# A change to a kernel

A Trainium2 kernel in Tile. Each change is traced through the code before it is run; then its result is given, and at the end why.

## The inputs

From the reference program:

~~~python
kernel_name = 'mk_gnn_resnorm_d1_gnn_r8_3df9fb'
_drawn_inputs = setup_inputs
def setup_inputs(seed: int=0):
    np.random.seed(seed)
    _w = jnp.asarray
    def _rec_inputs():
        import jax
        import jax.numpy as jnp
        _gk = jax.random.key(seed)
        x = -0.0006008 + 1.001 * jax.random.normal(jax.random.fold_in(_gk, 1), (6250, 128), jnp.float32)
        src = jax.random.randint(jax.random.fold_in(_gk, 2), (100000,), 0, 6250, jnp.int32)
        dst = jax.random.randint(jax.random.fold_in(_gk, 3), (100000,), 0, 6250, jnp.int32)
        _o = jnp.argsort(dst, stable=True)
        src = src[_o]
        dst = dst[_o]
        edge_attr_128 = 0.000167468 + 1.0002 * jax.random.normal(jax.random.fold_in(_gk, 11), (100000, 128), jnp.float32)
        return (x, src, dst, edge_attr_128)
    x, src, dst, edge_attr_128 = _rec_inputs()
    def _L0_gnn_setup():
        import jax, jax.numpy as jnp
        import numpy as np
        N_NODES = 2500
        N_EDGES = 40000
        D = 128
        LN_EPS = 1e-05
        key = jax.random.key(seed)
        k1, k2, k3, k4 = jax.random.split(key, 4)
        x = jax.random.normal(k1, (N_NODES, D), dtype=jnp.float32)
        edge_index = jax.random.randint(k2, (2, N_EDGES), 0, N_NODES, dtype=jnp.int64)
        edge_attr = jax.random.normal(k3, (N_EDGES, D), dtype=jnp.float32)
        W = jax.random.normal(k4, (3 * D, D), dtype=jnp.float32) / np.sqrt(3 * D)
        b = jnp.zeros((D,), dtype=jnp.float32)
        gamma = jnp.ones((D,), dtype=jnp.float32)
        beta = jnp.zeros((D,), dtype=jnp.float32)
        return {'x': x, 'edge_index': edge_index, 'edge_attr': edge_attr, 'W': W, 'b': b, 'gamma': gamma, 'beta': beta}
    _L0_gnn_all = _L0_gnn_setup()
    _L0_gnn_in = {k: v for k, v in _L0_gnn_all.items() if k in ('W', 'b', 'gamma', 'beta')}
    del _L0_gnn_all
    return {'x': x, 'src': src, 'dst': dst, 'edge_attr_128': edge_attr_128, 'L0_gnn_W': _L0_gnn_in['W'], 'L0_gnn_b': _L0_gnn_in['b'], 'L0_gnn_gamma': _L0_gnn_in['gamma'], 'L0_gnn_beta': _L0_gnn_in['beta']}
def setup_inputs(seed=0):
    import zlib
    import numpy as np
    out = dict(_drawn_inputs(seed))
    spreads = {'L0_gnn_b': (0.0, 0.1), 'L0_gnn_gamma': (1.0, 0.2), 'L0_gnn_beta': (0.0, 0.1)}
    factors = {}
    for name, (base, spread) in spreads.items():
        noise = np.random.default_rng([zlib.crc32(name.encode()), seed]).standard_normal(out[name].shape)
        drawn = base * np.exp(spread * noise) if base else spread * noise
        out[name] = jnp.asarray(drawn.astype(out[name].dtype))
    for name, factor in factors.items():
        out[name] = (out[name] * factor).astype(out[name].dtype)
    return out
~~~

## The kernel

This version passes the check below. Parts that the changes do not touch are left out, as marked.

~~~python
from contextlib import ExitStack
import concourse.bass as bass
import concourse.tile as tile
from concourse import mybir
from concourse._compat import with_exitstack
from concourse.masks import make_identity
F32 = mybir.dt.float32
BF16 = mybir.dt.bfloat16
I32 = mybir.dt.int32
AF = mybir.ActivationFunctionType
ALU = mybir.AluOpType
AX = mybir.AxisListType
P = 128
D = 128
LN_EPS = 1e-5
N = 6250
E = 100000
TILES = 782
LAST = E - (TILES - 1) * P
NB, BN = 50, 125
RUN = 8
# ... lines 22 to 37 stand in the diff
BIG = 1.0e4
def first_tiles():
    out = [0]
    for n, _, _, _ in SPLITS:
        out.append(out[-1] + n)
    assert out[-1] == TILES
    return out
def dram_ap(t, offset, ap):
    return bass.AP(tensor=t.tensor, offset=t.offset + offset, ap=ap)
def col_bc(t, n):
    return t.unsqueeze(2).to_broadcast([t.shape[0], t.shape[1], n])
def row_bc(t, n):
    return t.unsqueeze(1).to_broadcast([t.shape[0], n, t.shape[1]])
def flat(t):
    return t.rearrange("p t d -> p (t d)")
def fast_path(ctx, tc, io, bad_d):
    nc = tc.nc
    first_tile = first_tiles()
    const = ctx.enter_context(tc.tile_pool(name="const", bufs=1))
    dram = ctx.enter_context(tc.tile_pool(name="dram", bufs=1, space=bass.MemoryType.DRAM))
    psum = ctx.enter_context(tc.tile_pool(name="psum", bufs=1, space=bass.MemoryType.PSUM))
    xb_d = [dram.tile([3, hi - lo, D], BF16, name=f"xb_d{k}") for k, (lo, hi) in enumerate(TABLES)]
    drel_d = dram.tile([PIECES, PT * P], BF16, name="drel_d")
    sorted_d = [dram.tile([NB * k * P + n * P, ROW], F32, name=f"sorted{s}")
                for s, (n, k, _, _) in enumerate(SPLITS)]
    tabs = ctx.enter_context(tc.tile_pool(name="tabs", bufs=1))
    place_pool = ctx.enter_context(tc.tile_pool(name="place", bufs=1))
    edge = ctx.enter_context(tc.tile_pool(name="edge", bufs=2))
    early = ExitStack()
    setup = early.enter_context(tc.tile_pool(name="setup", bufs=1))
    proj_pool = early.enter_context(tc.tile_pool(name="proj", bufs=2))
    xT_of = {}
    def load_x(g, k):
        xT = proj_pool.tile([P, XG * P], F32, name="xT", bufs=4)
        n = min(XG * P, (NPAD if k == 0 else TABLES[-1][1]) - g * XG * P)
# ... lines 73 to 93 stand in the diff
    nc.gpsimd.iota(iota_i, pattern=[[1, P]], base=0, channel_multiplier=0)
    part_i = const.tile([P, 1], I32, name="part_i")
    nc.gpsimd.iota(part_i, pattern=[[1, 1]], base=0, channel_multiplier=1)
    ident = const.tile([P, P], F32, name="ident")
    make_identity(nc, ident)
    spare_i = setup.tile([P, TMAX], I32, name="spare_i")
    nc.gpsimd.iota(spare_i, pattern=[[P, TMAX]], base=0, channel_multiplier=1)
    eps = const.tile([P, 1], F32, name="eps")
    nc.vector.memset(eps, LN_EPS)
# ... lines 103 to 128 stand in the diff
    def clear(s, p0, n, queue):
        _, k, f, _ = SPLITS[s]
        parts = 2 * (k * P - f) // RUN
        return queue.dma_start(
            dram_ap(sorted_d[s], 2 * (p0 * k * P + f) * ROW,
                    [[RUN * ROW, parts], [2 * k * P * ROW, n], [1, RUN * ROW]]),
            row_bc(flat(empty[:parts, :, :]), n))
    sgn = const.tile([P, D], F32, name="sgn")
# ... lines 137 to 140 left out
    def signs():
        nc.vector.tensor_scalar(sgn, gamma_bc, 0.0, 2.0, op0=ALU.is_ge, op1=ALU.mult)
        nc.vector.tensor_scalar(sgn, sgn, -1.0, None, op0=ALU.add)
    def weights(j0, j1):
        nc.vector.tensor_reduce(wsum[:, j0:j1], w3[:, j0:j1, :], axis=AX.X, op=ALU.add)
        nc.vector.tensor_scalar(wmean[:, j0:j1], wsum[:, j0:j1], 1.0 / D, None, op0=ALU.mult)
        for j in range(j0, j1):
            nc.vector.scalar_tensor_tensor(w[:, j, :], w3[:, j, :], wmean[:, j:j + 1], sgn,
                                           op0=ALU.subtract, op1=ALU.mult)
    def biases():
        nc.vector.tensor_reduce(wsum[:, 3:4], b_bc.unsqueeze(1), axis=AX.X, op=ALU.add)
        nc.vector.tensor_scalar(wmean[:, 3:4], wsum[:, 3:4], 1.0 / D, None, op0=ALU.mult)
        nc.vector.scalar_tensor_tensor(bias, b_bc, wmean[:, 3:4], sgn, op0=ALU.subtract,
                                       op1=ALU.mult)
    bkt = const.tile([P, TILES], F32, name="bkt")
    bkt_h = const.tile([P, TILES], BF16, name="bkt_h")
    sloc = const.tile([P, TILES], F32, name="sloc")
    src_f = setup.tile([P, TILES], F32, name="src_f")
    def source_blocks(t0, t1):
        c = slice(t0, t1)
        nc.vector.tensor_copy(src_f[:, c], src_i[:, c])
        nc.vector.tensor_scalar(sloc[:, c], src_f[:, c], 0.5, 1.0 / NB, op0=ALU.add, op1=ALU.mult)
        nc.vector.tensor_scalar(sloc[:, c], sloc[:, c], -0.5, MAGIC, op0=ALU.add, op1=ALU.add)
        nc.vector.tensor_scalar(sloc[:, c], sloc[:, c], -MAGIC, None, op0=ALU.add)
        nc.vector.scalar_tensor_tensor(bkt[:, c], sloc[:, c], -float(NB), src_f[:, c],
                                       op0=ALU.mult, op1=ALU.add)
        nc.vector.tensor_copy(bkt_h[:, c], bkt[:, c])
        nc.vector.tensor_scalar(src_f[:, c], bkt[:, c], 0.5, -0.25, op0=ALU.mult, op1=ALU.add)
        nc.vector.tensor_scalar(src_f[:, c], src_f[:, c], MAGIC, None, op0=ALU.add)
        nc.vector.tensor_scalar(src_f[:, c], src_f[:, c], -MAGIC, None, op0=ALU.add)
        for s, (_, k, _, _) in enumerate(SPLITS):
            u0, u1 = max(t0, first_tile[s]), min(t1, first_tile[s + 1])
            if u0 < u1:
                nc.vector.scalar_tensor_tensor(bkt[:, u0:u1], src_f[:, u0:u1],
                                               2.0 * k * P - 2.0, bkt[:, u0:u1],
                                               op0=ALU.mult, op1=ALU.add)
# ... lines 177 to 192 stand in the diff
        nc.vector.tensor_reduce(ends[:, :, 1], dst_f, axis=AX.X, op=ALU.max)
        for h in range(2):
            nc.vector.tensor_scalar(ends[:, h, :], ends[:, h, :], dst_f[:, h, 0:1], None,
                                    op0=ALU.subtract)
        nc.vector.tensor_scalar(ends[:, :, 0], ends[:, :, 0], 0.0, None, op0=ALU.is_lt)
        nc.vector.tensor_scalar(ends[:, :, 1], ends[:, :, 1], WN - 0.5, None, op0=ALU.is_gt)
        for h in range(2):
            nc.vector.tensor_tensor(bad[:HALF, h:h + 1], ends[:, h, 0:1], ends[:, h, 1:2],
                                    op=ALU.add)
# ... lines 202 to 208 stand in the diff
            nc.vector.tensor_scalar(base_t[:, q0:q1], base_f[:, q0:q1], float(lo), float(hi - WN),
                                    op0=ALU.max, op1=ALU.min)
            nc.vector.tensor_scalar(base_c[:, q0:q1], base_t[:, q0:q1], -float(lo), None,
                                    op0=ALU.add)
    def check_bases():
        nc.vector.tensor_tensor(base_t, base_t, base_f, op=ALU.not_equal)
        nc.vector.tensor_reduce(bad[0:1, 3:4], base_t.unsqueeze(1), axis=AX.X, op=ALU.add)
# ... lines 216 to 248 stand in the diff
                if lo <= n0 < hi:
# ... lines 250 to 255 stand in the diff
        nc.vector.memset(r, -1.0)
    def places(s, t0, T):
        cap = SPLITS[s][1] * P
        oh = place_pool.tile([P, NB, TMAX], BF16, name="oh")
        sc = place_pool.tile([P, NB, TMAX], BF16, name="sc")
        far = place_pool.tile([P, NB, TMAX], F32, name="far")
        oh_v, sc_v, far_v = [
# ... lines 263 to 278 stand in the diff
        yield
        nc.vector.tensor_tensor(at, room[s], ps[:, 0:NB], op=ALU.add)
# ... lines 281 to 286 stand in the diff
        for k, (wt, v) in enumerate(((ident_h, sc_v), (ident, far_v))):
            for b in range(0, NB, PG):
                g = min(PG, NB - b)
                nc.tensor.matmul(sums[:, :g * T], wt, flat(v[:, b:b + g, :]),
                                 start=(k == 0 and b == 0), stop=(k == 1 and b + PG >= NB),
                                 skip_group_check=True)
        yield
        pos_t = place_pool.tile([P, TMAX], F32, name="pos")
        pos = pos_t[:, :T]
        nc.vector.tensor_reduce(pos, sums[:, :PG * T].rearrange("p (g t) -> p t g", g=PG),
                                axis=AX.X, op=ALU.add)
        place = place_pool.tile([P, TMAX], F32, name="place")
        nc.vector.scalar_tensor_tensor(place[:, :T], pos, 2.0, bkt[:, t0:t0 + T],
                                       op0=ALU.mult, op1=ALU.add)
        over = place_pool.tile([P, TMAX], F32, name="over")
        nc.vector.tensor_scalar(over[:, :T], pos, cap - 0.5, None, op0=ALU.is_gt)
        other = place_pool.tile([P, TMAX], F32, name="other")
        nc.vector.scalar_tensor_tensor(other[:, :T], spare[:, :T],
                                       float(NB * cap + (t0 - first_tile[s]) * P),
                                       place[:, :T], op0=ALU.add, op1=ALU.subtract)
# ... lines 307 to 312 stand in the diff
            n = place_pool.tile([P, NB], F32, name="n_edges")
            nc.vector.tensor_scalar(n, r, 1.0, None, op0=ALU.add)
            lo = place_pool.tile([P, NB], F32, name="lo")
            nc.vector.tensor_scalar(lo, n, float(f), None, op0=ALU.is_lt)
            nc.vector.scalar_tensor_tensor(lo, n, float(k * P), lo, op0=ALU.is_gt, op1=ALU.add)
            red = place_pool.tile([P, 1], F32, name="red")
            nc.vector.tensor_reduce(red, lo.unsqueeze(1), axis=AX.X, op=ALU.max)
            nc.vector.tensor_tensor(bad[:, 2:3], bad[:, 2:3], red, op=ALU.add)
    HS, DG = 8, 3
    hs_all = [const.tile([P, PT, ROW], F32, name=f"hs{i}") for i in range(HS)]
# ... lines 323 to 344 stand in the diff
        win = edge.tile([P, D], BF16, name="win", bufs=6)
        i = nc.sync.dma_start(win[:3 * WN, :], xb_d[k][:, bass.ds(base, WN), :])
        held["win", q] = win
        return i
    def edge_hot(q):
        if q >= PIECES:
            return
        m = min(PT, TILES - q * PT)
        c0 = q % DG * PT * P
        oh = edge.tile([P, PT * P], BF16, name="ohd", bufs=3)
        nc.vector.tensor_scalar(oh[:, :m * P], held[q // DG][1][:, c0:c0 + m * P], part_w, None,
                                op0=ALU.is_equal)
        held["oh", q] = oh
    def edges(s, q):
        t0 = q * PT
        m = min(PT, TILES - t0)
        c0 = q % DG * PT * P
        eT = held[q // DG][0][:, c0:c0 + m * P]
        oh, win = held.pop(("oh", q)), held.pop(("win", q))
        hs = hs_all[q % HS]
        hp = psum.tile([P, PT, P], F32, name="hp", bufs=2)
        for j in range(m):
            at = slice(j * P, (j + 1) * P)
            nc.tensor.matmul(hp[:, j, :], eT[:, at], w[:, 2, :], start=True, stop=False)
            nc.tensor.matmul(hp[:, j, :], oh[:3 * WN, at], win[:3 * WN, :],
                             start=False, stop=True)
        evict = nc.scalar.copy(hs[:, :m, 0:D], hp[:, :m, :])
        evicts[q] = evict
        with tc.issue_after(evict.ins):
            nc.scalar.copy(hs[:, :m, D], sloc[:, t0:t0 + m])
        for j in range(m):
            t = t0 + j
            parts = P if t < TILES - 1 else LAST
            i = nc.gpsimd.indirect_dma_start(
                out=sorted_d[s][:, :],
                out_offset=bass.IndirectOffsetOnAxis(ap=place_i[:parts, t:t + 1], axis=0),
                in_=hs[:parts, j, :], in_offset=None,
# ... lines 382 to 387 stand in the diff
        late["blk"] = ctx.enter_context(tc.tile_pool(name="blk", bufs=2))
        late["fin"] = ctx.enter_context(tc.tile_pool(name="fin", bufs=2))
    KMAX = max(k for _, k, _, _ in SPLITS)
    MS = 3
    msg_all = [const.tile([P, KMAX, ACW], F32, name=f"msg{i}") for i in range(MS)]
    for m_ in msg_all:
        nc.gpsimd.memset(m_[:, :, D:ACW], 1.0)
    cut = const.tile([P, D], F32, name="cut")
    g2 = const.tile([P, D], F32, name="g2")
    beta2 = const.tile([P, D], F32, name="beta2")
    def cuts():
        t = const.tile([P, D], F32, name="tmp_g")
        nc.vector.tensor_tensor(g2, gamma_bc, sgn, op=ALU.mult)
        nc.vector.tensor_scalar(t, g2, 1.0e-30, None, op0=ALU.max)
        nc.vector.reciprocal(t, t)
        nc.vector.tensor_tensor(t, t, beta_bc, op=ALU.mult)
        nc.vector.tensor_scalar(t, t, -1.0, BIG, op0=ALU.mult, op1=ALU.min)
        nc.vector.tensor_scalar(cut, t, -BIG, None, op0=ALU.max)
        nc.vector.tensor_scalar(t, t, BIG, None, op0=ALU.is_lt)
        nc.vector.tensor_tensor(g2, g2, t, op=ALU.mult)
        nc.vector.tensor_tensor(beta2, beta_bc, t, op=ALU.mult)
    class Block:
        made = 0
        def __init__(self, s, b):
            self.s, self.b, self.k = s, b, SPLITS[s][1]
# ... lines 413 to 423 stand in the diff
                            [[2 * k * ROW, P], [1, 2 * k * ROW]]))
                late["pair"] = pair
            pair = late["pair"]
            self.hl = bass.AP(tensor=pair.tensor, offset=pair.offset + self.b % 2 * ROW,
                              ap=[list(pair.ap[0]), [2 * ROW, k], [1, ROW]])
            self.ohe = blk.tile([P, KMAX, P], F32, name="ohe", bufs=3)
            nc.vector.tensor_tensor(self.ohe[:, :k, :],
                                    self.hl[:, :, D:D + 1].to_broadcast([P, k, P]),
# ... lines 432 to 438 stand in the diff
        def middle(self):
# ... lines 440 to 456 stand in the diff
            std = blk.tile([P, KMAX], F32, name="std")
            nc.scalar.activation(std[:, :k], ss[:, :k], AF.Sqrt, bias=eps, scale=1.0 / D)
            rstd = blk.tile([P, KMAX], F32, name="rstd")
            nc.vector.reciprocal(rstd[:, :k], std[:, :k])
            for (j0, m), sel in zip(self.groups(), sels):
                for j in range(m):
                    nc.vector.scalar_tensor_tensor(self.msg[:, j0 + j, 0:D], sel[:, j, :],
                                                   rstd[:, j0 + j:j0 + j + 1], cut,
                                                   op0=ALU.mult, op1=ALU.max)
        def end(self):
            k, b = self.k, self.b
            pa = psum.tile([P, 512], F32, name="pa")
# ... lines 469 to 473 left out
            else:
                nc.vector.tensor_tensor(acc[:, b, :], acc[:, b, :], pa[:, :ACW], op=ALU.add)
    FG = 5
    def finish(b0):
        fin = late["fin"]
        xs = fin.tile([P, FG, D], F32, name="xs")
        nc.sync.dma_start(flat(xs), io["xblk"][:, b0 * D:(b0 + FG) * D])
        y = fin.tile([P, FG, D], F32, name="y")
        nc.vector.tensor_tensor(y, acc[:, b0:b0 + FG, 0:D], row_bc(g2, FG), op=ALU.mult)
        nc.vector.tensor_tensor(y, y, xs, op=ALU.add)
        st = fin.tile([P, FG, 6], F32, name="fst")
        mv = fin.tile([P, FG, 2], F32, name="fmv")
        for j in range(FG):
            nc.vector.scalar_tensor_tensor(y[:, j, :], beta2, acc[:, b0 + j, D:D + 1], y[:, j, :],
                                           op0=ALU.mult, op1=ALU.add)
            nc.vector.bn_stats(st[:, j, :], y[:, j, :])
            nc.vector.bn_aggr(mv[:, j, :], st[:, j, :])
        std = fin.tile([P, FG], F32, name="fstd")
        nc.scalar.activation(std, mv[:, :, 1], AF.Sqrt, bias=eps)
        rstd = fin.tile([P, FG], F32, name="frstd")
        nc.vector.reciprocal(rstd, std)
        for j in range(FG):
            nc.vector.tensor_scalar(y[:, j, :], y[:, j, :], mv[:, j, 0:1], rstd[:, j:j + 1],
# ... lines 497 to 565 stand in the diff
            return
        if queue:
            x = Block(*queue.pop(0))
            x.begin()
            stage.append(x)
        if len(stage) > 1 or not queue:
            n_mid = [x for x in stage if not hasattr(x, "mid")]
            if n_mid and (len(n_mid) > 1 or not queue):
                n_mid[0].middle()
                n_mid[0].mid = True
        done = [x for x in stage if hasattr(x, "mid")]
        if len(done) > 1 or (done and not queue and len(stage) == len(done)):
            done[0].end()
            stage.remove(done[0])
# ... lines 580 to 608 stand in the diff
                q0 = (i - LAG) * NB // (slots - LAG)
                q1 = (i - LAG + 1) * NB // (slots - LAG)
# ... lines 611 to 624 stand in the diff
    n_done = 0
    while queue or stage:
        step()
        last = [x for x in ended if x.s == n_split - 1]
        while len(last) >= (n_done + 1) * FG:
            finish(n_done * FG)
            n_done += 1
    assert n_done * FG == NB
@with_exitstack
def gnn_resnorm_kernel(ctx, tc, io):
    nc = tc.nc
    keep = ctx.enter_context(tc.tile_pool(name="keep", bufs=1))
    bad_t = keep.tile([1, 1], I32, name="bad_t")
    with ExitStack() as inner:
        fast_path(inner, tc, io, bad_t)
    flag = nc.values_load(bad_t[0:1, 0:1], min_val=0, max_val=1 << 20,
                          skip_runtime_bounds_check_because="a sum of small counts")
    with tc.If(flag > 0):
        with ExitStack() as inner:
            general_path(inner, tc, io)
G_CHUNK = 16
G_GROUP = 4
G_NODES = 8
def general_path(ctx, tc, io):
    nc = tc.nc
    src, dst, ea = io["src"], io["dst"], io["ea"]
    n_rows = -(-(N + P) // P) * P
    zrows = n_rows // P
    const = ctx.enter_context(tc.tile_pool(name="g_const", bufs=1))
    dram = ctx.enter_context(tc.tile_pool(name="g_dram", bufs=1, space=bass.MemoryType.DRAM))
    psum = ctx.enter_context(tc.tile_pool(name="g_psum", bufs=2, space=bass.MemoryType.PSUM))
# ... lines 656 to 658 left out
    groups = [(b0, min(G_NODES, NB - b0)) for b0 in range(0, NB, G_NODES)]
    def by_block(t, b0, n):
        return dram_ap(t, b0 * D, [[NB * D, BN], [D, n], [1, D]])
    x_sb = const.tile([P, NB, D], F32, name="g_x_sb")
    nc.sync.dma_start(flat(x_sb), io["xblk"])
    ident = const.tile([P, P], F32, name="g_ident")
    make_identity(nc, ident)
    wn = const.tile([P, 2, D], F32, name="g_wn")
    nc.scalar.dma_start(wn, io["W"][0:2 * D, :].rearrange("(k p) d -> p k d", p=P))
    we = const.tile([P, D], F32, name="g_we")
    nc.scalar.dma_start(we, io["W"][2 * D:3 * D, :])
# ... lines 670 to 672 left out
    for t, v in ((b_bc, io["b"]), (gamma_bc, io["gamma"]), (beta_bc, io["beta"])):
        nc.scalar.dma_start(t, dram_ap(v, 0, [[0, P], [1, D]]))
    eps = const.tile([P, 1], F32, name="g_eps")
    nc.vector.memset(eps, LN_EPS)
    kmm = const.tile([P, P], I32, name="g_kmm")
    nc.gpsimd.iota(kmm, pattern=[[-1, P]], base=0, channel_multiplier=1)
    before = const.tile([P, P], F32, name="g_before")
    nc.vector.tensor_scalar(before, kmm, 0.0, None, op0=ALU.is_ge)
    spare_i = const.tile([P, 1], I32, name="g_spare_i")
    nc.gpsimd.iota(spare_i, pattern=[[1, 1]], base=N, channel_multiplier=1)
    spare = const.tile([P, 1], F32, name="g_spare")
    nc.vector.tensor_copy(spare, spare_i)
    with tc.tile_pool(name="g_node", bufs=2) as node:
        zero = node.tile([P, zrows * D], F32, name="g_zero", bufs=1)
# ... lines 687 to 689 left out
        for b0, n in groups:
            xa = node.tile([P, G_NODES, D], F32, name="g_xa")
            xb = node.tile([P, G_NODES, D], F32, name="g_xb")
            for j in range(n):
                pt = psum.tile([P, G_GROUP, D], F32, name="g_pt")
                nc.tensor.transpose(pt[:, 0, :BN], x_sb[:BN, b0 + j, :], ident[:BN, :BN])
                xT = node.tile([P, D], F32, name="g_xT")
                nc.scalar.copy(xT[:, :BN], pt[:, 0, :BN])
                ph = psum.tile([P, G_GROUP, D], F32, name="g_ph")
                nc.tensor.matmul(ph[:BN, 0:2, :], xT[:, :BN], wn, start=True, stop=True)
# ... lines 700 to 712 left out
    with tc.tile_pool(name="g_load", bufs=2) as load, tc.tile_pool(name="g_work", bufs=2) as work:
        for e0, parts, n in chunks:
# ... lines 715 to 729 left out
            for j0 in range(0, n, G_GROUP):
# ... lines 731 to 748 left out
                first = work.tile([P, G_GROUP], F32, name="g_first")
# ... lines 750 to 760 left out
                eT = work.tile([P, G_GROUP, P], F32, name="g_eT")
# ... lines 762 to 803 left out
    with tc.tile_pool(name="g_fin", bufs=2) as fin:
# ... lines 805 to 827 left out
def kernel(**inputs):
# ... lines 829 to 838 left out
    xT = xp.reshape(P, NB, D).transpose(2, 1, 0).reshape(D, NB * P)
# ... lines 840 to 843 left out
    srcT = np.pad(src, (0, pad)).reshape(TILES, P).T
    eT = np.pad(ea, ((0, pad), (0, 0))).T
    dstC = np.pad(dst, (0, PIECES * PT * P - E), mode="edge").reshape(PIECES, PT * P)
# ... lines 847 to 854 left out
    io = {k[3:]: nc.dram_tensor(k, v.shape, mybir.dt.from_np(v.dtype), kind="ExternalInput").ap()
          for k, v in arrays.items()}
    io["out"] = nc.dram_tensor("out", (P, NB * D), F32, kind="ExternalOutput").ap()
# ... lines 858 to 861 left out
~~~

## The check

Each version is built for the chip and then run in the instruction-level simulator with its race detector on. The run must end, and the outputs must be finite and agree with the reference within bounds. A version can fail by a data race, a semaphore race, a deadlock, NaN or inf, wrong values, a read of memory that it has not written, or a refusal by the build. The simulator fills memory that was never written with NaN and refuses most reads of bytes that still belong to an earlier tile. Tile gives a tile its slot at its first write; tiles of one tag take their slots in the order in which the code first writes them, while other ready work may be reordered; a deadlock over slots is found when the kernel is built.

## Change 1, to the kernel above

~~~diff
--- before.py
+++ after.py
@@ -22,16 +22,16 @@
 NPAD = 6400
 PT = 4
 WN = 42
-TABLES = [(0, 1024), (512, 6656)]
-FIRST_TABLE = 28
+TABLES = [(0, 512), (0, 1536), (1024, 6656)]
 PIECES = 196
+TABLE_FROM = [0, 13, 40, PIECES]
 HALF = PIECES // 2
-SPLITS = [(160, 4, 312, [16, 48, 48, 48]), (160, 4, 312, [54, 54, 52]), (160, 4, 312, [54, 54, 52]),
-          (160, 4, 312, [54, 54, 52]), (142, 4, 272, [48, 48, 46])]
-TMAX = 54
-PG = 9
+SPLITS = [(208, 5, 424, [8, 24, 56, 60, 60]), (208, 5, 424, [52] * 4), (204, 5, 416, [51] * 4),
+          (162, 4, 316, [54] * 3)]
+EARLY = 22
+TMAX = 60
+PG = 8
 XG = 4
-G = 4
 ROW = 132
 ACW = 130
 MAGIC = 12582912.0
@@ -73,21 +73,23 @@
         nc.sync.dma_start(xT[:, :n], io[("xT", "xN")[k]][:, g * XG * P:g * XG * P + n])
         xT_of[g, k] = xT
     n0 = SPLITS[0][3][0]
-    src_i = setup.tile([P, TILES], I32, name="src_i")
-    nc.sync.dma_start(src_i[:, :n0], io["srcT"][:, :n0])
-    load_x(0, 1)
-    dst_i = setup.tile([HALF, 2, PT * P], I32, name="dst_i")
-    nc.sync.dma_start(dst_i, io["dstC"])
-    load_x(1, 1)
-    nc.sync.dma_start(src_i[:, n0:], io["srcT"][:, n0:])
     b_bc = const.tile([P, D], F32, name="b_bc")
     gamma_bc = const.tile([P, D], F32, name="gamma_bc")
     beta_bc = const.tile([P, D], F32, name="beta_bc")
     w3 = const.tile([P, 3, D], F32, name="w3")
+    w_in = io["W"].rearrange("(k p) d -> p k d", p=P)
+    src_i = setup.tile([P, TILES], I32, name="src_i")
+    dst_i = setup.tile([HALF, 2, PT * P], I32, name="dst_i")
+    base_i = setup.tile([1, PIECES], I32, name="base_i")
+    nc.scalar.dma_start(w3[:, 1, :], w_in[:, 1, :])
+    nc.sync.dma_start(src_i[:, :n0], io["srcT"][:, :n0])
     nc.scalar.dma_start(gamma_bc, dram_ap(io["gamma"], 0, [[0, P], [1, D]]))
-    nc.scalar.dma_start(w3, io["W"].rearrange("(k p) d -> p k d", p=P))
-    base_i = setup.tile([1, PIECES], I32, name="base_i")
+    load_x(0, 1)
+    nc.scalar.dma_start(dst_i, io["dstC"])
+    nc.sync.dma_start(src_i[:, n0:], io["srcT"][:, n0:])
     nc.scalar.dma_start(base_i, io["base"])
+    nc.scalar.dma_start(w3[:, 2, :], w_in[:, 2, :])
+    nc.scalar.dma_start(w3[:, 0, :], w_in[:, 0, :])
     for t, v in ((b_bc, io["b"]), (beta_bc, io["beta"])):
         nc.scalar.dma_start(t, dram_ap(v, 0, [[0, P], [1, D]]))
     iota_i = const.tile([P, P], I32, name="iota_i")
@@ -103,26 +105,28 @@
     ones_h = const.tile([P, P], BF16, name="ones_h")
     nc.vector.memset(ones_h, 1.0)
     iota_row = const.tile([P, P], F32, name="iota_row")
-    nc.vector.tensor_copy(iota_row, iota_i)
     beside = psum.tile([P, 512], F32, name="beside")
     iota_p, zero_p, at = beside[:, 0:P], beside[:, P:P + 1], beside[:, 2 * P:2 * P + NB]
-    nc.vector.tensor_copy(iota_p, iota_i)
-    nc.vector.memset(zero_p, 0.0)
     part = const.tile([P, 1], F32, name="part")
-    nc.vector.tensor_copy(part, part_i)
     before = const.tile([P, P], BF16, name="before")
-    nc.vector.tensor_scalar(before, iota_row, part, None, op0=ALU.is_gt)
     ident_h = const.tile([P, P], BF16, name="ident_h")
-    nc.vector.tensor_copy(ident_h, ident)
     spare = const.tile([P, TMAX], F32, name="spare")
-    nc.vector.tensor_copy(spare, spare_i)
     part_w = const.tile([P, 1], F32, name="part_w")
     over_w = const.tile([P, 2], F32, name="over_w")
-    nc.vector.tensor_scalar(over_w[:, 0:1], part, WN - 0.5, float(WN), op0=ALU.is_gt, op1=ALU.mult)
-    nc.vector.tensor_scalar(over_w[:, 1:2], part, 2 * WN - 0.5, float(WN), op0=ALU.is_gt,
-                            op1=ALU.mult)
-    nc.vector.tensor_tensor(part_w, part, over_w[:, 0:1], op=ALU.subtract)
-    nc.vector.tensor_tensor(part_w, part_w, over_w[:, 1:2], op=ALU.subtract)
+    def constants():
+        nc.vector.tensor_copy(iota_p, iota_i)
+        nc.vector.tensor_copy(iota_row, iota_i)
+        nc.vector.tensor_copy(part, part_i)
+        nc.vector.memset(zero_p, 0.0)
+        nc.vector.tensor_scalar(before, iota_row, part, None, op0=ALU.is_gt)
+        nc.vector.tensor_copy(spare, spare_i)
+        nc.vector.tensor_scalar(over_w[:, 0:1], part, WN - 0.5, float(WN), op0=ALU.is_gt,
+                                op1=ALU.mult)
+        nc.vector.tensor_scalar(over_w[:, 1:2], part, 2 * WN - 0.5, float(WN), op0=ALU.is_gt,
+                                op1=ALU.mult)
+        nc.vector.tensor_tensor(part_w, part, over_w[:, 0:1], op=ALU.subtract)
+        nc.vector.tensor_tensor(part_w, part_w, over_w[:, 1:2], op=ALU.subtract)
+        nc.vector.tensor_copy(ident_h, ident)
     empty = const.tile([P, RUN, ROW], F32, name="empty")
     nc.gpsimd.memset(empty, 0.0)
     nc.gpsimd.memset(empty[:, :, D:D + 1], 200.0)
@@ -177,16 +181,18 @@
         if t1 == TILES:
             for p0 in range(LAST, P, 32):
                 nc.vector.memset(bkt_h[p0:p0 + 32, TILES - 1:TILES], 99.0)
-    bad = const.tile([P, 4], F32, name="bad")
+    bad = const.tile([P, 5], F32, name="bad")
     nc.vector.memset(bad, 0.0)
     dst_f = setup.tile([HALF, 2, PT * P], F32, name="dst_f")
-    def windows():
-        nc.vector.tensor_copy(flat(dst_f), flat(dst_i))
-        drel = setup.tile([HALF, 2, PT * P], BF16, name="drel")
-        for h in range(2):
-            nc.vector.tensor_scalar(drel[:, h, :], dst_f[:, h, :], dst_f[:, h, 0:1], None,
-                                    op0=ALU.subtract)
-        nc.sync.dma_start(drel_d.rearrange("(p h) e -> p (h e)", h=2), flat(drel))
+    drel = setup.tile([HALF, 2, PT * P], BF16, name="drel")
+    def windows(k):
+        if k == 0:
+            nc.vector.tensor_copy(flat(dst_f), flat(dst_i))
+        else:
+            nc.vector.tensor_scalar(drel[:, k - 1, :], dst_f[:, k - 1, :], dst_f[:, k - 1, 0:1],
+                                    None, op0=ALU.subtract)
+        if k == 2:
+            nc.gpsimd.dma_start(drel_d.rearrange("(p h) e -> p (h e)", h=2), flat(drel))
     def check_windows():
         ends = setup.tile([HALF, 2, 2], F32, name="ends")
         nc.vector.tensor_reduce(ends[:, :, 0], dst_f, axis=AX.X, op=ALU.min)
@@ -202,7 +208,7 @@
     base_f = setup.tile([1, PIECES], F32, name="base_f")
     base_t = setup.tile([1, PIECES], F32, name="base_t")
     base_c = const.tile([1, PIECES], I32, name="base_c")
-    pieces_of = [(0, FIRST_TABLE), (FIRST_TABLE, PIECES)]
+    pieces_of = list(zip(TABLE_FROM, TABLE_FROM[1:]))
     def bases():
         nc.vector.tensor_copy(base_f, base_i)
         for (q0, q1), (lo, hi) in zip(pieces_of, TABLES):
@@ -216,33 +222,35 @@
     xa = tabs.tile([P, NB, 3 * D], BF16, name="xa")
     acc = tabs.tile([P, NB, ACW], F32, name="acc")
     n_proj = [-(-NB // XG), TABLES[-1][1] // (XG * P)]
-    def project_a(g, k):
-        m = min(XG, NB - g * XG) if k == 0 else XG
+    def project(g, k):
+        t0 = g * XG
+        m = min(XG, NB - t0) if k == 0 else XG
         xT = xT_of.pop((g, k))
-        ps = psum.tile([P, 4, P], F32, name="hp", bufs=2)
+        ps = psum.tile([P, XG, P], F32, name=("sel", "tr")[g % 2], bufs=2)
         for j in range(m):
             nc.tensor.matmul(ps[:, j, :], xT[:, j * P:(j + 1) * P], w[:, k, :],
                              start=True, stop=True)
-        xT_of["ps", g, k] = ps
-    def project_b(g, k):
-        t0 = g * XG
-        m = min(XG, NB - t0) if k == 0 else XG
-        ps = xT_of.pop(("ps", g, k))
+        yield
         full = ps[:, :m, :]
         if k == 0:
             o = [xa[:, t0:t0 + m, i * D:(i + 1) * D] for i in range(3)]
-            full_t = proj_pool.tile([P, XG, D], F32, name="full")
+            full_t = proj_pool.tile([P, XG, D], F32, name="full", bufs=4)
             full = full_t[:, :m, :]
             nc.vector.tensor_tensor(full, ps[:, :m, :], row_bc(bias, m), op=ALU.add)
+            yield
         else:
-            xb_t = proj_pool.tile([P, 3, XG, D], BF16, name="xb")
+            xb_t = proj_pool.tile([P, 3, XG, D], BF16, name="xb", bufs=6)
             o = [xb_t[:, i, :, :] for i in range(3)]
         nc.scalar.copy(o[0], full)
-        rest_t = proj_pool.tile([P, XG, D], F32, name="rest")
+        yield
+        rest_t = proj_pool.tile([P, XG, D], F32, name="rest", bufs=4)
         rest = rest_t[:, :m, :]
         nc.vector.tensor_tensor(rest, full, o[0], op=ALU.subtract)
+        yield
         nc.scalar.copy(o[1], rest)
+        yield
         nc.vector.tensor_tensor(o[2], rest, o[1], op=ALU.subtract)
+        yield
         if k == 1:
             n0 = g * XG * P
             for (lo, hi), t in zip(TABLES, xb_d):
@@ -250,6 +258,7 @@
                     nc.sync.dma_start(
                         dram_ap(t, (n0 - lo) * D, [[XG * D, P], [(hi - lo) * D, 3], [1, XG * D]]),
                         xb_t.rearrange("p i t d -> p i (t d)"))
+        yield
     room = [const.tile([P, NB], F32, name=f"room{s}") for s in range(len(SPLITS))]
     place_i = const.tile([P, TILES], I32, name="place_i")
     for r in room:
@@ -263,16 +272,18 @@
             bass.AP(tensor=t.tensor, offset=t.offset, ap=[list(t.ap[0]), [T, NB], [1, T]])
             for t in (oh, sc, far)]
         nc.vector.tensor_tensor(oh_v, row_bc(bkt_h[:, t0:t0 + T], NB),
-                                col_bc(iota_p[:, :NB], T),
-                                op=ALU.is_equal)
+                                col_bc(iota_p[:, :NB], T), op=ALU.is_equal)
+        yield
         nc.vector.tensor_tensor_scan(flat(sc_v), flat(oh_v),
                                      zero_p.to_broadcast([P, NB * T]), 0.0,
                                      op0=ALU.add, op1=ALU.max)
+        yield
         end = place_pool.tile([P, NB + 1], F32, name="end")
         nc.vector.memset(end[:, 0:1], 0.0)
         nc.vector.tensor_copy(end[:, 1:], sc_v[:, :, T - 1])
         cnt = place_pool.tile([P, NB], BF16, name="cnt")
         nc.vector.tensor_tensor(cnt, end[:, 1:], end[:, :NB], op=ALU.subtract)
+        yield
         ps = psum.tile([P, 512], F32, name="pa")
         nc.tensor.matmul(ps[:, 0:NB], before, cnt, start=True, stop=True)
         nc.tensor.matmul(ps[:, NB:2 * NB], ones_h, cnt, start=True, stop=True)
@@ -281,6 +292,7 @@
         nc.vector.tensor_tensor(room[s], room[s], ps[:, NB:2 * NB], op=ALU.add)
         nc.vector.tensor_tensor(at, at, end[:, :NB], op=ALU.subtract)
         nc.vector.tensor_tensor(far_v, oh_v, col_bc(at, T), op=ALU.mult)
+        yield
         nc.vector.tensor_tensor(sc_v, sc_v, oh_v, op=ALU.mult)
         yield
         sums = psum.tile([P, 512], F32, name="pa")
@@ -307,6 +319,10 @@
         nc.vector.tensor_tensor(other[:, :T], other[:, :T], over[:, :T], op=ALU.mult)
         nc.vector.tensor_tensor(place_i[:, t0:t0 + T], place[:, :T], other[:, :T], op=ALU.add)
         yield
+    def check_early():
+        n = place_pool.tile([P, NB], F32, name="n_edges")
+        nc.vector.tensor_scalar(n, room[0], SPLITS[0][2] - 0.5, None, op0=ALU.is_gt)
+        nc.vector.tensor_reduce(bad[:, 4:5], n.unsqueeze(1), axis=AX.X, op=ALU.max)
     def check_rooms():
         for s, r in enumerate(room):
             _, k, f, _ = SPLITS[s]
@@ -323,22 +339,24 @@
     for h in hs_all:
         nc.gpsimd.memset(h[:, :, D:ROW], 0.0)
     held, evicts = {}, {}
-    def edge_loads(q):
+    def edge_loads(q, queue=None):
         if q % DG or q >= PIECES:
             return
         t0 = q * PT
         g = min(DG, PIECES - q)
         eT = edge.tile([P, DG * PT * P], F32, name="eT", bufs=2)
-        cols = min(g * PT * P, (TILES - t0) * P)
-        nc.sync.dma_start(eT[:, :cols], io["eT"][:, t0 * P:t0 * P + cols])
         db = edge.tile([P, DG * PT * P], BF16, name="db", bufs=2)
-        nc.sync.dma_start(db[:, :g * PT * P],
-                          dram_ap(drel_d, q * PT * P, [[0, P], [1, g * PT * P]]))
+        for n in ([(0, g)] if q else [(i, 1) for i in range(g)]):
+            c0, c1 = n[0] * PT * P, min((n[0] + n[1]) * PT * P, (TILES - t0) * P)
+            nc.sync.dma_start(eT[:, c0:c1], io["eT"][:, t0 * P + c0:t0 * P + c1])
+            c1 = (n[0] + n[1]) * PT * P
+            (nc.sync if q else nc.gpsimd).dma_start(
+                db[:, c0:c1], dram_ap(drel_d, t0 * P + c0, [[0, P], [1, c1 - c0]]))
         held[q // DG] = (eT, db)
     def edge_window(q):
         if q >= PIECES:
             return
-        k = int(q >= FIRST_TABLE)
+        k = sum(q >= x for x in TABLE_FROM[1:])
         base = nc.values_load(base_c[0:1, q:q + 1], engines=[mybir.EngineType.SP],
                               min_val=0, max_val=TABLES[k][1] - TABLES[k][0] - WN,
                               skip_runtime_bounds_check_because="kept inside the table")
@@ -382,6 +400,9 @@
             )
             tc.declare_no_dep(i.ins, group=f"scatter{s}", reason="rows of different edges")
             tc.add_to_no_dep_group(f"scatter{s}", i.ins)
+            if q < EARLY:
+                tc.declare_no_dep(i.ins, group="clear", reason="see check_early")
+                tc.add_to_no_dep_group("early", i.ins)
     late = {}
     def open_late():
         early.close()
@@ -413,11 +434,11 @@
             self.msg = msg_all[Block.made % MS]
             Block.made += 1
         def groups(self):
-            return [(j0, min(G, self.k - j0)) for j0 in range(0, self.k, G)]
+            return [(0, self.k)] if self.k <= PT else [(0, 3), (3, self.k - 3)]
         def begin(self):
             blk, k = late["blk"], self.k
             if self.b % 2 == 0:
-                pair = blk.tile([P, 2 * KMAX, ROW], F32, name="hl", bufs=3)
+                pair = blk.tile([P, 2 * KMAX, ROW], F32, name="hl", bufs=2)
                 nc.sync.dma_start(
                     flat(pair[:, :2 * k, :]),
                     dram_ap(sorted_d[self.s], self.b * k * P * ROW,
@@ -432,7 +453,7 @@
                                     row_bc(iota_p, k), op=ALU.is_equal)
             self.ohn = blk.tile([P, KMAX, P], BF16, name="ohn", bufs=3)
             for j0, m in self.groups():
-                tr = psum.tile([P, G, P], F32, name="tr", bufs=2)
+                tr = psum.tile([P, PT, P], F32, name="tr", bufs=2)
                 for j in range(m):
                     nc.tensor.transpose(tr[:, j, :], self.ohe[:, j0 + j, :], ident)
                 nc.scalar.copy(self.ohn[:, j0:j0 + m, :], tr[:, :m, :])
@@ -440,17 +461,23 @@
             blk, k = late["blk"], self.k
             ss = blk.tile([P, KMAX], F32, name="ss")
             sq = blk.tile([P, P], F32, name="sq")
-            sels = []
+            sels, at_end = [], self.s == n_split - 1
             for j0, m in self.groups():
-                sel = psum.tile([P, G, P], F32, name="sel", bufs=2)
+                sel = psum.tile([P, PT, P], F32, bufs=2,
+                                name="hp" if at_end and (self.b + j0) % 2 else "sel")
                 sels.append(sel)
-                nc.tensor.matmul(sel[:, :m, :], ident, self.hl[:, j0:j0 + m, 0:D],
-                                 start=True, stop=False)
+                rows = self.hl[:, j0:j0 + m, 0:D]
+                on_pe = j0 == 0
+                if on_pe:
+                    nc.tensor.matmul(sel[:, :m, :], ident, rows, start=True, stop=False)
                 for j in range(m):
                     for i in range(3):
                         nc.tensor.matmul(sel[:, j, :], self.ohn[:, j0 + j, :],
                                          xa[:, self.b, i * D:(i + 1) * D],
-                                         start=False, stop=(j == m - 1 and i == 2))
+                                         start=not on_pe and i == 0,
+                                         stop=(j == m - 1 and i == 2) if on_pe else i == 2)
+                if not on_pe:
+                    nc.vector.tensor_tensor(sel[:, :m, :], sel[:, :m, :], rows, op=ALU.add)
                 for j in range(m):
                     nc.scalar.activation(sq, sel[:, j, :], AF.Square,
                                          accum_out=ss[:, j0 + j:j0 + j + 1])
@@ -497,69 +524,76 @@
                                     op0=ALU.subtract, op1=ALU.mult)
         nc.sync.dma_start(io["out"][:, b0 * D:(b0 + FG) * D], flat(y))
     n_split = len(SPLITS)
-    def place_parts(s):
-        out, t = [], first_tile[s]
-        for T in SPLITS[s][3]:
-            out.append(lambda t=t, T=T: places(s, t, T))
-            t += T
-        assert t == first_tile[s + 1]
-        return out
     def run(g, n=1):
         for _ in range(n):
             next(g, None)
-    first = places(0, 0, n0)
+    n_step = 8
+    pieces = []
+    for s in range(n_split):
+        t = first_tile[s]
+        for T in SPLITS[s][3]:
+            pieces.append((t / PT, places(s, t, T)))
+            t += T
+        assert t == first_tile[s + 1]
     order = ExitStack()
     order.enter_context(tc.manual_schedule(engines={
         mybir.EngineType.PE, mybir.EngineType.DVE, mybir.EngineType.Activation,
         mybir.EngineType.SP}))
-    for p0 in range(0, NB // 2, 5):
-        clear(0, p0, 5, nc.gpsimd)
-    source_blocks(0, n0)
+    constants()
     signs()
     weights(1, 2)
-    project_a(0, 1)
-    run(first)
+    groups = [project(0, 1)]
+    run(groups[0])
+    first, second = pieces[0][1], pieces[1][1]
+    source_blocks(0, n0)
+    load_x(1, 1)
+    windows(0)
+    run(groups[0], 2)
+    windows(1)
+    edge_loads(0)
     load_x(2, 1)
-    load_x(3, 1)
-    windows()
-    edge_loads(0)
-    project_b(0, 1)
-    project_a(1, 1)
-    run(first, 2)
+    run(groups[0], 1)
+    windows(2)
+    run(groups[0], 2)
     bases()
-    project_b(1, 1)
-    weights(2, 3)
-    run(first, 2)
     for q in range(3):
         edge_window(q)
-    edge_loads(3)
+    load_x(3, 1)
+    run(first, 4)
+    weights(2, 3)
+    groups.append(project(1, 1))
+    run(groups[1], 2)
+    run(first, 2)
     edge_hot(0)
+    run(first)
+    run(groups[1])
+    groups.append(project(2, 1))
+    run(groups[2], 2)
+    source_blocks(n0, 8 * n0)
+    run(first)
     edge_hot(1)
-    source_blocks(n0, TILES)
-    weights(0, 1)
-    biases()
-    place_steps = []
-    for s in range(n_split):
-        t = first_tile[s]
-        for T in SPLITS[s][3]:
-            if t:
-                g = places(s, t, T)
-                if s == 0:
-                    place_steps += [(t + T * k / 4, g, 1) for k in range(4)]
-                else:
-                    place_steps += [(t, g, 2), (t + T / 2, g, 2)]
-            t += T
-        assert t == first_tile[s + 1]
-    side_x = []
-    todo = [(g, 1) for g in range(2, n_proj[1])] + [(g, 0) for g in range(n_proj[0])]
-    for i, x in enumerate(todo):
-        side_x.append(lambda x=x: project_a(*x))
-        def rest(x=x, ahead=todo[i + 2:i + 3]):
-            project_b(*x)
-            for y in ahead:
-                load_x(*y)
-        side_x.append(rest)
-    side_x += [check_windows, check_bases, cuts]
+    run(second, 3)
+    run(groups[1])
+    run(groups[2])
+    todo = [(g, 1) for g in range(3, n_proj[1])] + [(g, 0) for g in range(n_proj[0])]
+    loads = todo[1:]
+    others = {1: lambda: source_blocks(8 * n0, TILES // 2),
+              3: lambda: source_blocks(TILES // 2, TILES),
+              4: lambda: weights(0, 1), 5: biases, 10: check_early, 44: check_windows,
+              45: check_bases, 46: cuts, 48: lambda: open_late()}
+    steps_at = {}
+    for n, (want, g) in enumerate(pieces):
+        if n == 0:
+            continue
+        if n == 1:
+            at_slots = [0, 0, 0, 1, 1]
+        elif want <= first_tile[1] / PT + 1:
+            at_slots = [int(want) - n_step - (2 if n == 2 else 4) + i for i in range(n_step)]
+            at_slots = [max(1, x) for x in at_slots]
+        else:
+            at_slots = [int(want) - 12] * 5 + [int(want) - 7] * 3
+        for x in at_slots:
+            steps_at.setdefault(x, []).append(g)
     queue = []
     def step():
         if not queue and not stage:
@@ -580,29 +614,40 @@
             ended.append(done[0])
     stage, ended = [], []
     LAG = 5
-    n_x, done_x = len(side_x), 0
+    cleared = {s: 0 for s in range(n_split)}
+    def clear_pairs(s, n):
+        for p0 in range(cleared[s], min(cleared[s] + n, NB // 2)):
+            i = clear(s, p0, 1, nc.sync)
+            if s == 0:
+                tc.declare_no_dep(i.ins, group="early", reason="see check_early")
+                tc.add_to_no_dep_group("clear", i.ins)
+            cleared[s] = p0 + 1
     for s, (n_tiles, _, _, _) in enumerate(SPLITS):
         p0, p1 = first_tile[s] // PT, -(-first_tile[s + 1] // PT)
         slots = p1 - p0
         for i in range(slots):
             q = p0 + i
-            edge_loads(q + 4)
+            for g in groups:
+                run(g)
+            edge_loads(q + 3)
             w_in = edge_window(q + 3)
             edge_hot(q + 2)
             edges(s, q)
-            if s + 1 < n_split and 5 <= i < 5 + NB // 2:
+            if s == 0:
+                if todo and (todo[0][1] or q % 2 == 0):
+                    groups = groups[-5:] + [project(*todo.pop(0))]
+                    run(groups[-1])
+                    if loads:
+                        load_x(*loads.pop(0))
+                if q in others:
+                    others[q]()
+                if 2 <= i:
+                    clear_pairs(0, 2)
+            if s + 1 < n_split and i >= slots - 30:
                 with tc.issue_after(w_in.ins):
-                    clear(s + 1, i - 5, 1, nc.sync)
-            ahead = min(16 + 12 * (q + 1), 64 + 5.2 * (q - 3)) if q > 3 else 16 + 12 * (q + 1)
-            while place_steps and place_steps[0][0] <= ahead:
-                run(*place_steps.pop(0)[1:])
-            if s == 0:
-                want = min(n_x, int(1.4 * (i + 1)))
-                for _ in range(want - done_x):
-                    side_x.pop(0)()
-                done_x = want
-            if s == 0 and not side_x and not late:
-                open_late()
+                    clear_pairs(s + 1, 1)
+            for g in steps_at.pop(q, []):
+                run(g)
             if s > 0 and i == LAG:
                 queue += [(s - 1, b) for b in range(NB)]
             if s > 0 and i >= LAG:
@@ -611,14 +656,16 @@
                 for _ in range(q1 - q0):
                     step()
         if s == 0:
+            assert not todo and late
             order.close()
+    assert not steps_at and all(cleared[s] == NB // 2 for s in cleared)
     check_rooms()
     total = psum.tile([P, 512], F32, name="pa")
     ones_f = const.tile([P, 1], F32, name="ones_f")
     nc.vector.memset(ones_f, 1.0)
-    nc.tensor.matmul(total[0:1, 0:4], ones_f, bad, start=True, stop=True)
+    nc.tensor.matmul(total[0:1, 0:5], ones_f, bad, start=True, stop=True)
     bad_n = const.tile([1, 1], F32, name="bad_n")
-    nc.vector.tensor_reduce(bad_n, total[0:1, 0:4].unsqueeze(1), axis=AX.X, op=ALU.add)
+    nc.vector.tensor_reduce(bad_n, total[0:1, 0:5].unsqueeze(1), axis=AX.X, op=ALU.add)
     nc.vector.tensor_copy(bad_d, bad_n)
     ended.clear()
     queue += [(n_split - 1, b) for b in range(NB)]
~~~

### Trace

1. Hunks in order.
- Constants: three `TABLES`, four `SPLITS` with k=5,5,5,4, `TMAX` 60, `PG` 8, `EARLY` 22.
- Loads: `w3` in three DMAs, queues reshuffled.
- `constants()`: the same vector instructions, issued later.
- `bad` gets 5 columns; `windows(k)` is split; the `drel_d` store moves to gpsimd.
- `project` becomes a generator; `ps` moves from tag `hp` to `sel`/`tr`; `full`, `rest`, `xb` get more bufs.
- `places`: more yields. `check_early` is new.
- `edge_loads`: split DMAs for q=0, with `db` on gpsimd.
- No-dep groups "clear" and "early" on `sorted_d[0]`.
- `Block`: two groups (0,3),(3,2); second group added on DVE; tag `hp` at the end; `hl` bufs 2.
- Schedule rewritten; `clear_pairs` on sync; `total` sums 5 columns.

2. Shapes. first_tile = 0, 208, 416, 620, 782, all inner ones multiples of 4. Sub-lists sum to 208, 208, 204, 162. `PG*T` is at most 8·60=480, inside one bank; NB=50 gives a last group of 2. `parts` = 2·(640−424)/8=54, then 54, 56, and 2·(512−316)/8=49, all whole. `places` now has 3+1+2+1+1 = 8 yields, equal to `n_step`.

3. Prologue order for `drel_d`. The code runs `windows(0)`, `run(groups[0], 2)`, `windows(1)`, `edge_loads(0)`, `load_x(2, 1)`, `run(groups[0], 1)`, `windows(2)`. `windows(1)` writes only `drel[:, 0, :]` in SBUF. The one writer of `drel_d` is `if k == 2: nc.gpsimd.dma_start(drel_d.rearrange(...), flat(drel))`. Does anything read `drel_d` before that line? In `edge_loads(0)`, g=3 and q=0, so n runs over (0,1),(1,1),(2,1), and each trip issues `nc.gpsimd.dma_start(db[:, c0:c1], dram_ap(drel_d, t0 * P + c0, ...))` with c0 = 0, 512, 1024. These three reads of rows 0 to 2 of `drel_d` are traced before `windows(2)`. In the old code `windows()` held the store and stood before `edge_loads(0)`.

4. Following it. Tile draws dependencies from the access history in trace order. At the three reads the tile `drel_d` has no writer, so they get no wait for data; the later store becomes a write after read and is ordered behind them. No printed line between the `dram.tile` call and `edge_loads(0)` writes `drel_d`; the input loads go to SBUF tiles. The omitted lines 137 to 140 stand among the `const` tiles of the weights. So `db` for pieces 0 to 2 is loaded from DRAM bytes that were never written. Here the first access is a read, so the builder could also object; the Trainium skill does not say. In the simulator the bytes are NaN or the read is refused. If NaN flowed on, `edge_hot(0)` to `edge_hot(2)` would compare `is_equal` against `part_w`, give all zeros, and drop the destination term for 1536 edges, while `check_windows` reads `dst_f` and would leave `bad` at zero. The earliest event in that chain is the read itself, in the prologue, on every schedule.

5. Tables. Piece q starts at edge 512q, node about 32q. q=12: base about 384, limit 512−42=470. q=13..39: up to about 1250, limit 1494. q=40: about 1280, above 1024. Table 0 is written by `project(0,1)`: 1+2+1+2 = 6 steps before `bases()`; for k=1 the yields fall after matmul, copy, subtract, copy, subtract, and the DMA comes on step 6... counting again: step 1 matmul, 2 copy, 3 subtract, 4 copy, 5 subtract, 6 DMA. Six steps are run, so `xb_d[0]` is stored before `edge_window(0)`. Group 1 has 4 prologue steps and group 2 has 3; they store at q=1 and q=2, before `edge_window(13)` at q=10. Groups 3 to 12 start at q=0..9 and store by q=14; `edge_window(40)` comes at q=37.

6. Generator window. `groups[-5:] + [new]` keeps six. A k=1 group gets one step at creation and five more before it drops: six, enough. A k=0 group starts every second slot from q=10 to q=34 and needs six steps; it survives longer. `weights(0,1)` at q=4 and `biases` at q=5 precede q=10. `todo` is empty well before `open_late()` at q=48.

7. `places` interleaving, with `oh`, `end`, `at` single-buffered. `first`: 4+2+1+1 = 8 steps; `second` starts after it, with 3 steps plus slots 0,0,0,1,1. It covers tiles 8..31, first scattered at q=2. n=2: want 8, slots −2..5 clamp to 1,1,1,1,2,3,4,5, appended after n=1's in slot 1; needed at q=8. n=3: want 22, slots 10..17. n=4: want 37, slots 25..32. n=5: want 52, slots 40..47. n=6: want 65, slots 53 and 58; n=7 at 66. No two overlap. `source_blocks(64, 391)` runs at q=1, after n=2's tiles 32..87 are... `others[1]` is called before `steps_at.pop(1)`, so `bkt_h` for tiles 64..87 is written first. `weights(2,3)` precedes `edges(0,0)`.

8. PSUM banks. `beside` 1, `pa` 1, `hp` 2, `sel` 2, `tr` 2: eight, each `[P,4,128]` fp32 = 2 KiB. For the k=1 groups `sel` and `tr` each take a new projection tile every second slot, read by steps 2 and 3, so they are freed in two slots, ahead of reuse. In the prologue `project(2,1)` takes the second `sel` slot. `pa` `ps` is last read at step 5 and `sums` is written at step 7; no other `pa` user runs in split 0.

9. `Block.middle`, second group. Each j opens with `start=True` at i=0 and finishes its three matmuls before the next j starts; the Trainium skill's page "PSUM — Partial Sum Buffer" states that a first matmul clears bits, not data, so slice 0 stays. The DVE add has one PSUM input and an fp32 PSUM output, which is legal. Two `sel` tiles per block fit bufs 2.

10. Clears against early scatters. Clears cover places ≥ f=424 per block and start at i=2, two pairs a slot, finished at i=14. Scatters with q<22 are declared independent; 88 tiles give about 225 edges per block, under 424. Overflow rows lie past NB·cap. Scatters from q=22 keep their dependency. Splits 1 to 3: `i >= slots - 30` gives 30 slots for 25 pairs. Mean counts 532, 532, 522, 413 lie between f and cap by over four deviations. Whether the detector accepts disjoint indirect rows rests on unseen code; this is a possible race, met later.

11. SBUF. `xb` 6×3 KiB, `full` and `rest` 8 KiB each, `oh`/`sc`/`far` 24 KB; the total cannot be formed from the printed lines, so a refusal for space stays possible and unproven.

12. Weighing. The read of `drel_d` by `edge_loads(0)` ahead of `windows(2)` is certain on every schedule and falls in the prologue. A build refusal for space or for the unwritten tile would come earlier but is not shown by printed lines; the clear/scatter race is only possible and later; wrong values would be the downstream form. The forecast is a read of never-written memory.

Verdict before the run: it reads memory that it has not written, or goes out of bounds (chance of passing: 5 in 100).

### Result

The version was refused by the build.

~~~text
ValueError: Not enough space for pool "proj" with 42 kb per partition, max_allocated=0 in MemoryType.SB. There was 27.375 kb per partition left
  Pool allocated at kernel.py:68
  line 906, in kernel: gnn_resnorm_kernel(tc, io)
~~~

## Trying a fix

The build says that pool "proj" needs 42 kb per partition and 27.375 kb was left. Its four tags give 42: xT 4·2, full 4·2, xb 6·3, rest 4·2. The change added the last three counts. A repair must free 14.625 kb without a slot wait on a later line. Older generators run first in each slot, so when step 2 of a group writes xb, only three older xb tiles await their store: 4 suffice. By the same order rest needs 2 and full 1. The sum is 8+2+12+8/2 = 26 kb. Cutting xT would cost load-ahead and still need these cuts. Steps 3 and 4 also hold: edge_loads(0) reads drel_d before windows(2) writes it, a second fault behind the refusal, so that call moves below windows(2).

~~~diff
--- before.py
+++ after.py
@@ -235,14 +235,14 @@
         if k == 0:
             o = [xa[:, t0:t0 + m, i * D:(i + 1) * D] for i in range(3)]
-            full_t = proj_pool.tile([P, XG, D], F32, name="full", bufs=4)
+            full_t = proj_pool.tile([P, XG, D], F32, name="full", bufs=1)
             full = full_t[:, :m, :]
             nc.vector.tensor_tensor(full, ps[:, :m, :], row_bc(bias, m), op=ALU.add)
             yield
         else:
-            xb_t = proj_pool.tile([P, 3, XG, D], BF16, name="xb", bufs=6)
+            xb_t = proj_pool.tile([P, 3, XG, D], BF16, name="xb", bufs=4)
             o = [xb_t[:, i, :, :] for i in range(3)]
         nc.scalar.copy(o[0], full)
         yield
-        rest_t = proj_pool.tile([P, XG, D], F32, name="rest", bufs=4)
+        rest_t = proj_pool.tile([P, XG, D], F32, name="rest", bufs=2)
         rest = rest_t[:, :m, :]
         nc.vector.tensor_tensor(rest, full, o[0], op=ALU.subtract)
@@ -551,8 +551,8 @@
     run(groups[0], 2)
     windows(1)
-    edge_loads(0)
     load_x(2, 1)
     run(groups[0], 1)
     windows(2)
+    edge_loads(0)
     run(groups[0], 2)
     bases()
~~~

26 kb fits 27.375 kb, and each reused slot has its last use on an earlier line of the manual schedule. The blk and fin pools come to about 43.6 kb against about 46.1 kb once setup and proj close. The moved loads follow the store of drel_d and still precede edge_hot(0). The open risks are the detector's view of the clear and early groups on sorted_d[0], and a slot fault hidden until now. A pass is somewhat more likely than not. Chance of passing: 66 in 100.

The patched version passed the check.

The run confirms that the pool fits and that the reduced counts build; the patched version was not run on a chip. The patch cures the shortage and gives up some slack between projection groups. The cause says of cutting `xT` that it would "still need these cuts". Not all of them: with `xT` at 3, `full` could have 2 instead of 1 and the sum is again 26. The try also puts the blk and fin pools at about 43.6 kb. Their printed tiles come to about 33 kb, so the conclusion that they fit in 46.1 kb holds. No run tested the move of `edge_loads(0)` alone.

## Why change 1 failed

SBUF pools open together must fit in one partition, and tiles of one tag share `bufs` slots. The Trainium skill's page "SBUF — State Buffer" gives about 208 KiB usable per partition. Before the change `full`, `xb` and `rest` took the pool's own `bufs=2`, so "proj" needed 8 + 4 + 6 + 4 = 22 KiB. `TMAX` 60 and `KMAX` 5 also shrink the room beside it, by at least 2400 and 1560 bytes.

On a chip. The build refuses this version, so no program exists and nothing reaches a chip.

The trace in hindsight. Step 11 went wrong: "the total cannot be formed from the printed lines". It sized the grown tiles but never added up "proj" or the other pools. The printed shapes give about 48.5 KiB for `const`, 62.9 for `tabs` (`xa`, `acc`), 25.1 for `place`, 22.5 for `edge` and 18.7 for `setup`. That is about 178 KiB, and 220 with "proj", above 208 even without the omitted tiles. Step 12's "not shown by printed lines" is therefore false, and a build refusal outranks any fault met in the simulator.

Steps 3 and 4 read the trace order correctly, but no run shows what the early read does: the refusal came first, and the patched version has `edge_loads(0)` after `windows(2)`. The race that step 10 left possible did not show in the patched version, which keeps the "clear" and "early" groups and passes.

A slip in step 6: a k=1 group gets six further steps before it drops, not five; the conclusion holds.

To carry over. When a change raises `bufs` or tile sizes in an SBUF pool, add tile bytes × `bufs` for that pool and for every pool open beside it, and compare with about 208 KiB per partition; a lower bound from the visible tiles can already settle it. Do this before ranking run-time faults, because a refusal for space is met first.
